# A change to a kernel

A Trainium2 kernel in Tile for eight cores. Each change is traced through the code before it is run; then its result is given, and at the end why.

## The reference

~~~python
import numpy as np
import jax
import jax.numpy as jnp
def _softmax(x, axis=-1):
    return jax.nn.softmax(x, axis=axis)
def _gelu(x):
    return jax.nn.gelu(x, approximate=True)
def _silu(x):
    return jax.nn.silu(x)
def _sigmoid(x):
    return jax.nn.sigmoid(x)
def _layernorm(x, axis=-1, eps=1e-05):
    m = jnp.mean(x, axis=axis, keepdims=True)
    v = jnp.var(x, axis=axis, keepdims=True)
    return (x - m) / jnp.sqrt(v + eps)
def _scatter_add(tgt, idx, src, axis=0):
    return tgt.at[idx].add(src)
def _segment_sum(src, seg, n):
    return jax.ops.segment_sum(src, seg, n)
kernel_name = 'mk_adaln_d1_jaxref_r8_cdbb3a'
def setup_float32(seed: int=0):
    np.random.seed(seed)
    _w = jnp.asarray
    def _L0_attn_setup():
        import jax, jax.numpy as jnp
        import numpy as np
        B, S, HID, QK, H = (2, 256, 256, 256, 16)
        DK, DV = (QK // H, HID // H)
        EPS = 1e-05
        key = jax.random.key(0)
        ks = jax.random.split(key, 8)
        sd = 1.0 / np.sqrt(HID)
        inp = {'x': jax.random.normal(ks[0], (B, S, HID), jnp.float32), 'wq': jax.random.normal(ks[1], (HID, QK), jnp.float32) * sd, 'bq': jnp.zeros((QK,), jnp.float32), 'wk': jax.random.normal(ks[2], (HID, QK), jnp.float32) * sd, 'bk': jnp.zeros((QK,), jnp.float32), 'wv': jax.random.normal(ks[3], (HID, HID), jnp.float32) * sd, 'bv': jnp.zeros((HID,), jnp.float32), 'wg': jax.random.normal(ks[4], (HID, HID), jnp.float32) * sd, 'bg': jnp.zeros((HID,), jnp.float32), 'wo': jax.random.normal(ks[5], (HID, HID), jnp.float32) * sd, 'bo': jnp.zeros((HID,), jnp.float32), 'gn_w': jnp.ones((HID,), jnp.float32), 'gn_b': jnp.zeros((HID,), jnp.float32), 'gamma': 1.0 - jnp.exp(jnp.linspace(-np.log(32.0), -np.log(512.0), H)).astype(jnp.float32)}
        return inp
    _L0_attn_in = _L0_attn_setup()
    def _L0_ffn_setup():
        import jax, jax.numpy as jnp
        import numpy as np
        NUM_EXPERTS = 8
        TOP_K = 2
        EMB = 256
        MLP = 512
        B, S = (4, 128)
        key = jax.random.key(0)
        ks = jax.random.split(key, 5)
        scale_x = 1.0
        return {'x': jax.random.normal(ks[0], (B, S, EMB), dtype=jnp.float32), 'gate_kernel': jax.random.normal(ks[1], (EMB, NUM_EXPERTS), dtype=jnp.float32) / np.sqrt(EMB), 'w0_kernel': jax.random.normal(ks[2], (NUM_EXPERTS, EMB, MLP), dtype=jnp.float32) / np.sqrt(EMB), 'w1_kernel': jax.random.normal(ks[3], (NUM_EXPERTS, EMB, MLP), dtype=jnp.float32) / np.sqrt(EMB), 'wo_kernel': jax.random.normal(ks[4], (NUM_EXPERTS, MLP, EMB), dtype=jnp.float32) / np.sqrt(MLP)}
    _L0_ffn_in = _L0_ffn_setup()
    _L0_c = _w((lambda *s: np.random.randn(*s).astype(np.float32) * 0.05)(4, 256))
    _L0_wmod = _w((lambda *s: np.random.randn(*s).astype(np.float32) * 0.05)(256, 6 * 256) * 256 ** (-0.5))
    _d = {'L0_attn_x': _L0_attn_in['x'], 'L0_attn_wq': _L0_attn_in['wq'], 'L0_attn_bq': _L0_attn_in['bq'], 'L0_attn_wk': _L0_attn_in['wk'], 'L0_attn_bk': _L0_attn_in['bk'], 'L0_attn_wv': _L0_attn_in['wv'], 'L0_attn_bv': _L0_attn_in['bv'], 'L0_attn_wg': _L0_attn_in['wg'], 'L0_attn_bg': _L0_attn_in['bg'], 'L0_attn_wo': _L0_attn_in['wo'], 'L0_attn_bo': _L0_attn_in['bo'], 'L0_attn_gn_w': _L0_attn_in['gn_w'], 'L0_attn_gn_b': _L0_attn_in['gn_b'], 'L0_attn_gamma': _L0_attn_in['gamma'], 'L0_ffn_gate_kernel': _L0_ffn_in['gate_kernel'], 'L0_ffn_w0_kernel': _L0_ffn_in['w0_kernel'], 'L0_ffn_w1_kernel': _L0_ffn_in['w1_kernel'], 'L0_ffn_wo_kernel': _L0_ffn_in['wo_kernel'], 'L0_c': _L0_c, 'L0_wmod': _L0_wmod}
    _x0 = _d['L0_attn_x']
    _d['L0_attn_x'] = jax.random.normal(jax.random.fold_in(jax.random.key(0), 1), (4, 512, 256), dtype=_x0.dtype)
    del _x0
    return _d
def reference_float32(L0_attn_x, L0_attn_wq, L0_attn_bq, L0_attn_wk, L0_attn_bk, L0_attn_wv, L0_attn_bv, L0_attn_wg, L0_attn_bg, L0_attn_wo, L0_attn_bo, L0_attn_gn_w, L0_attn_gn_b, L0_attn_gamma, L0_ffn_gate_kernel, L0_ffn_w0_kernel, L0_ffn_w1_kernel, L0_ffn_wo_kernel, L0_c, L0_wmod):
    def _L0_attn_ref(x, wq, bq, wk, bk, wv, bv, wg, bg, wo, bo, gn_w, gn_b, gamma):
        import jax, jax.numpy as jnp
        import numpy as np
        B, S, HID, QK, H = (2, 256, 256, 256, 16)
        DK, DV = (QK // H, HID // H)
        EPS = 1e-05
        b, s, hid = x.shape
        h = gamma.shape[0]
        dk = wq.shape[1] // h
        dv = hid // h
        q = (x @ wq + bq).reshape(b, s, h, dk).transpose(0, 2, 1, 3)
        k = (x @ wk + bk).reshape(b, s, h, dk).transpose(0, 2, 1, 3)
        v = (x @ wv + bv).reshape(b, s, h, dv).transpose(0, 2, 1, 3)
        idx = jnp.arange(s)
        diff = idx[:, None] - idx[None, :]
        expn = jnp.maximum(diff, 0).astype(x.dtype)
        dmask = jnp.where(diff >= 0, gamma[:, None, None] ** expn, 0.0)
        scores = jnp.einsum('bhnd,bhmd->bhnm', q, k) * dmask
        ret = jnp.einsum('bhnm,bhmv->bhnv', scores, v)
        mean = ret.mean(axis=(2, 3), keepdims=True)
        var = ((ret - mean) ** 2).mean(axis=(2, 3), keepdims=True)
        norm = (ret - mean) * jax.lax.rsqrt(var + EPS)
        norm = norm * gn_w.reshape(h, dv)[None, :, None, :] + gn_b.reshape(h, dv)[None, :, None, :]
        ro = norm.transpose(0, 2, 1, 3).reshape(b, s, hid)
        gate = jax.nn.silu(x @ wg + bg)
        out = gate * ro @ wo + bo
        return out
    def _L0_ffn_ref(x, gate_kernel, w0_kernel, w1_kernel, wo_kernel):
        import jax, jax.numpy as jnp
        import numpy as np
        NUM_EXPERTS = 8
        TOP_K = 2
        EMB = 256
        MLP = 512
        B, S = (4, 128)
        gate_logits = jnp.einsum('bsd,de->bse', x, gate_kernel)
        top_k_weights, top_k_indices = jax.lax.top_k(gate_logits, TOP_K)
        top_k_weights = jax.nn.softmax(top_k_weights.astype(jnp.float32), axis=-1).astype(x.dtype)
        one_hot = jax.nn.one_hot(top_k_indices, NUM_EXPERTS, dtype=x.dtype)
        combine = jnp.einsum('bsk,bske->bse', top_k_weights, one_hot)
        h0 = jnp.einsum('bsd,edm->bsem', x, w0_kernel)
        h1 = jnp.einsum('bsd,edm->bsem', x, w1_kernel)
        inter = jax.nn.silu(h0) * h1
        out = jnp.einsum('bse,bsem,emd->bsd', combine, inter, wo_kernel)
        return out
    x = L0_attn_x
    mod = (_silu(L0_c) @ L0_wmod).reshape(L0_c.shape[0], 6, 1, -1)
    sa, ca, ga, sb, cb, gb = (mod[:, 0], mod[:, 1], mod[:, 2], mod[:, 3], mod[:, 4], mod[:, 5])
    ga = (2 * (ga >= 0) - 1) * jnp.maximum(jnp.abs(ga), 0.25)
    gb = (2 * (gb >= 0) - 1) * jnp.maximum(jnp.abs(gb), 0.25)
    h = _layernorm(x, axis=-1) * (1 + ca) + sa
    x = x + ga * _L0_attn_ref(h, L0_attn_wq, L0_attn_bq, L0_attn_wk, L0_attn_bk, L0_attn_wv, L0_attn_bv, L0_attn_wg, L0_attn_bg, L0_attn_wo, L0_attn_bo, L0_attn_gn_w, L0_attn_gn_b, L0_attn_gamma)
    h = _layernorm(x, axis=-1) * (1 + cb) + sb
    x = x + gb * _L0_ffn_ref(h, L0_ffn_gate_kernel, L0_ffn_w0_kernel, L0_ffn_w1_kernel, L0_ffn_wo_kernel)
    return x
_drawn_inputs = setup_float32
def setup_float32(seed=0):
    import zlib
    import numpy as np
    out = dict(_drawn_inputs(seed))
    spreads = {'L0_attn_bq': (0.0, 0.45),
     'L0_attn_bk': (0.0, 0.39),
     'L0_attn_bv': (0.0, 0.381),
     'L0_attn_bg': (0.0, 0.438),
     'L0_attn_bo': (0.0, 0.286),
     'L0_attn_gn_w': (1.0, 0.2),
     'L0_attn_gn_b': (0.0, 0.416)}
    factors = {}
    for name, (base, spread) in spreads.items():
        noise = np.random.default_rng([zlib.crc32(name.encode()), seed]).standard_normal(out[name].shape)
        drawn = base * np.exp(spread * noise) if base else spread * noise
        out[name] = jnp.asarray(drawn.astype(out[name].dtype))
    for name, factor in factors.items():
        out[name] = (out[name] * factor).astype(out[name].dtype)
    return out
def setup_inputs():
    return {k: jnp.asarray(v).astype(jnp.bfloat16) for k, v in setup_float32(0).items()}
def reference(**inputs):
    out = reference_float32(**{k: v.astype(jnp.float32) for k, v in inputs.items()})
    return jax.tree.map(lambda v: v.astype(jnp.bfloat16), out)
~~~

## The kernel

This version passes the check below.

~~~python
import concourse.bass as bass
import concourse.tile as tile
from concourse import mybir
from concourse.libnrt import (
    PhysicalAddress,
    get_dma_mask_from_physical,
    logical_to_physical_core_id,
)
F32 = mybir.dt.float32
BF = mybir.dt.bfloat16
I32 = mybir.dt.int32
U32 = mybir.dt.uint32
ALU = mybir.AluOpType
ACT = mybir.ActivationFunctionType
ENG = mybir.EngineType
EPS = 1e-5
C = 96
def input_shard_spec():
    b = ("core_a", "core_b")
    spec = {"L0_attn_x": (b, None, None), "L0_c": (b, None)}
    for n in ("wq", "wk", "wv", "wg"):
        spec["L0_attn_" + n] = (None, "hbm")
    for n in ("bq", "bk", "bv", "bg", "gn_w", "gn_b", "gamma"):
        spec["L0_attn_" + n] = ("hbm",)
    return spec
def kernel(tc, ins, outs):
    nc = tc.nc
    A = {k.replace("L0_", "").replace("attn_", "").replace("ffn_", "f_"): v[:] for k, v in ins.items()}
    out = outs[0][:]
    pid = nc.partition_id()
    hh = pid % 2
    with (
        tc.sbuf_pool(name="cst", bufs=1) as cst,
        tc.sbuf_pool(name="wts", bufs=1) as wts,
        tc.sbuf_pool(name="act", bufs=1) as act,
        tc.sbuf_pool(name="rot", bufs=2) as rot,
    ):
        def wview(n):
            return A[n].rearrange("(k p) n -> p k n", p=128)
        GGr = act.tile([128, 2, 256], BF, name="GGr")
        abr = act.tile([128, 2], F32, name="abr")
        F = act.tile([128, 8, 512], BF, name="F")
        Fz = F[:].rearrange("p r n -> p (r n)").bitcast(U32)
        nc.vector.memset(Fz[:, 0:1024], 0)
        nc.gpsimd.memset(Fz[:, 1024:2048], 0)
        with tc.collective(replica_groups=[list(range(8))], shared_outs=[GGr[:], abr[:], F[:]], sems=4) as cc:
            with (
                tc.psum_pool(name="ps1", bufs=1) as ps1,
                tc.psum_pool(name="pp", bufs=3) as pp,
                tc.manual_schedule(),
            ):
                ps2cm = tc.psum_pool(name="ps2", bufs=1)
                ps2 = ps2cm.__enter__()
                growb = cst.tile([128, 8], BF, name="growb")
                cT = cst.tile([128, 2], BF, name="cT")
                nc.scalar.dma_start(cT[:], A["c"].rearrange("o (k p) -> p (o k)", p=128), allow_slow_non_contiguous=True)
                wmod = wts.tile([128, 2, 1536], BF, name="wmod")
                wmv = A["wmod"].rearrange("(k p) n -> p k n", p=128)
                nc.scalar.dma_start(wmod[:, :, 0:512], wmv[:, :, 0:512])
                xb = act.tile([128, 4, 256], BF, name="xb")
                xv = A["x"][0].rearrange("(t p) d -> p t d", p=128)
                for h in range(2):
                    nc.sync.dma_start(xb[:, 2 * h:2 * h + 2, :], xv[:, 2 * h:2 * h + 2, :])
                nc.sync.dma_start(growb[:], A["gamma"].partition_broadcast(128))
                wqT = wts.tile([128, 2, 128], BF, name="wqT")
                wkv = wts.tile([128, 2, 256], BF, name="wkv")
                wgT = wts.tile([128, 2, 128], BF, name="wgT")
                nc.sync.dma_start(wkv[:, :, 0:128], wview("wk"))
                nc.sync.dma_start(wqT[:], wview("wq"))
                nc.sync.dma_start(wkv[:, :, 128:256], wview("wv"))
                zr = cst.tile([128, 128], F32, name="zr")
                brow = cst.tile([128, 256], BF, name="brow")
                ones = cst.tile([128, 128], BF, name="ones")
                nc.vector.memset(ones[:], 1.0)
                nc.vector.memset(brow[:].bitcast(U32), 0)
                nc.sync.dma_start(brow[0:1, 0:128], A["bk"].rearrange("(o n) -> o n", o=1))
                nc.sync.dma_start(brow[0:1, 128:256], A["bv"].rearrange("(o n) -> o n", o=1))
                nc.sync.dma_start(wgT[:], wview("wg"))
                nc.sync.dma_start(wmod[:, :, 512:1536], wmv[:, :, 512:1536])
                wo = wts.tile([128, 2, 256], BF, name="wo")
                nc.sync.dma_start(wo[:, 0, :], A["wo"][bass.ds(hh * 128, 128), :])
                nc.sync.dma_start(wo[:, 1, :], A["wo"][bass.ds(128 - hh * 128, 128), :])
                xo = act.tile([128, 2, 256], BF, name="xo")
                nc.sync.dma_start(xo[:], A["x"][0, bass.ds(hh * 256, 256), :].rearrange("(t p) d -> p t d", p=128))
                w0 = wts.tile([128, 8, 2, 512], BF, name="w0")
                w1 = wts.tile([128, 8, 2, 512], BF, name="w1")
                w2 = wts.tile([128, 8, 4, 256], BF, name="w2")
                bob = cst.tile([128, 256], BF, name="bob")
                nc.vector.memset(bob[:].bitcast(U32), 0)
                gk = wts.tile([128, 2, 8], BF, name="gk")
                nc.sync.dma_start(bob[0:1, :], A["bo"].rearrange("(o n) -> o n", o=1))
                nc.sync.dma_start(gk[:], A["f_gate_kernel"].rearrange("(k p) n -> p k n", p=128))
                def wload(e):
                    nc.sync.dma_start(w0[:, e], A["f_w0_kernel"][e].rearrange("(k p) n -> p k n", p=128))
                    nc.sync.dma_start(w1[:, e], A["f_w1_kernel"][e].rearrange("(k p) n -> p k n", p=128))
                    nc.sync.dma_start(w2[:, e], A["f_wo_kernel"][e].rearrange("(k p) n -> p k n", p=128))
                for e in range(4):
                    wload(e)
                ident = cst.tile([128, 128], BF, name="ident")
                nc.vector.memset(ident[:], 1.0)
                cols = cst.tile([128, 6], BF, name="cols")
                colf = cst.tile([128, 6], F32, name="colf")
                gsrc = A["gamma"]
                def colload(i, n):
                    nc.gpsimd.dma_start(cols[:, i:i + 1], A[n].rearrange("(p o) -> p o", o=1), allow_slow_non_contiguous=True)
                colload(0, "bq")
                colload(1, "bk")
                nc.gpsimd.dma_start(cols[:, 2:3], bass.AP(gsrc.tensor, gsrc.offset, [[1, 8], [0, 16], [1, 1]]),
                                    allow_slow_non_contiguous=True)
                nc.gpsimd.affine_select(out=ident[:], in_=ident[:], pattern=[[1, 128]], compare_op=ALU.is_equal,
                                        fill=0.0, base=0, channel_multiplier=-1)
                ipar = cst.tile([128, 2], I32, name="ipar")
                nc.gpsimd.iota(ipar[:], pattern=[[0, 2]], base=0, channel_multiplier=1)
                mhalf = cst.tile([128, 2], F32, name="mhalf")
                nc.vector.memset(mhalf[:], -0.5)
                epsr = cst.tile([128, 1], F32, name="epsr")
                nc.vector.memset(epsr[:], 0.0)
                vb = act.tile([128, 4, 8 * 128 + 128], BF, name="vb")
                GG = act.tile([128, 2, 2, 256], BF, name="GG")
                ob = act.tile([128, 512], BF, name="ob")
                x1 = act.tile([128, 2, 256], F32, name="x1")
                D = cst.tile([128, 8, 128], BF, name="D")
                sc = cst.tile([128, 2], BF, name="sc")
                nc.scalar.activation(sc[:], cT[:], ACT.Silu)
                vbz = vb[:, 2:4, :].rearrange("p c n -> p (c n)").bitcast(F32)
                nc.scalar.activation(vbz, epsr[:, 0:1].to_broadcast([128, 1152]), ACT.Copy)
                def dscan(hs):
                    for h in range(hs.start, hs.stop):
                        nc.vector.tensor_tensor_scan(D[:, h, :], growb[:, h:h + 1].to_broadcast([128, 128]), ident[:], 0.0, ALU.mult, ALU.add)
                st = act.tile([128, 4, 6], F32, name="st")
                mv = act.tile([128, 4, 2], F32, name="mv")
                rs = act.tile([128, 4], F32, name="rs")
                xn = act.tile([128, 4, 256], BF, name="xn")
                def lnstat(t):
                    nc.vector.bn_stats(st[:, t, :], xb[:, t, :])
                    nc.vector.bn_aggr(mv[:, t, :], st[:, t, :])
                    if t % 2:
                        ts = slice(t - 1, t + 1)
                        nc.vector.tensor_scalar(rs[:, ts], mv[:, ts, 1], EPS, None, ALU.add)
                        nc.gpsimd.tensor_tensor(rs[:, ts], rs[:, ts], mhalf[:], ALU.pow)
                lnstat(0)
                lnstat(1)
                nc.gpsimd.memset(vb[:, 0:2, :].rearrange("p c n -> p (c n)").bitcast(U32), 0)
                nc.gpsimd.memset(zr[:], 0.0)
                nc.vector.tensor_scalar(ipar[:], ipar[:], 4, 1, ALU.logical_shift_right, ALU.bitwise_and)
                nc.vector.bn_stats(st[:, 2, :], xb[:, 2, :])
                nc.vector.bn_aggr(mv[:, 2, :], st[:, 2, :])
                mpar = cst.tile([128, 2], F32, name="mpar")
                bd = cst.tile([128, 128], BF, name="bd")
                bda = cst.tile([128, 128], F32, name="bda")
                tri = cst.tile([128, 128], BF, name="tri")
                itc = cst.tile([128, C], BF, name="itc")
                it8 = cst.tile([128, 8], U32, name="it8")
                scb = cst.tile([128, 2, 128], BF, name="scb")
                modc = cst.tile([128, 8], F32, name="modc")
                def sel(t, v):
                    nc.gpsimd.memset(t[:], v)
                    tv = t[:].rearrange("p (a b) -> p a b", b=16)
                    nc.gpsimd.affine_select(out=tv, in_=tv, pattern=[[-16, 8], [0, 16]], compare_op=ALU.is_ge,
                                            fill=0.0, base=0, channel_multiplier=1)
                    nc.gpsimd.affine_select(out=tv, in_=tv, pattern=[[16, 8], [0, 16]], compare_op=ALU.is_ge,
                                            fill=0.0, base=15, channel_multiplier=-1)
                def vdiag(c):
                    return vb[:, c, 0:8 * 144].rearrange("p (h x) -> p h x", x=144)[:, :, 0:16]
                dk8 = D[:, :, 127]
                Dq = cst.tile([128, 128], F32, name="Dq")
                g128 = Dq[:, 127:128]
                bqe = cst.tile([128, 2], F32, name="bqe")
                hT = act.tile([128, 2, 512], BF, name="hT")
                qeo = act.tile([128, 2, 512], BF, name="qeo")
                qd = act.tile([128, 512], BF, name="qd")
                kT = act.tile([128, 512], BF, name="kT")
                kd = act.tile([128, 3, 128], BF, name="kd")
                sb_ = act.tile([128, 3, 128], BF, name="sb_")
                st2 = act.tile([128, 4, 6], F32, name="st2")
                gab = act.tile([128, 512], F32, name="gab")
                gsg = act.tile([128, 512], F32, name="gsg")
                wos = wts.tile([128, 2, 256], BF, name="wos")
                bog = act.tile([128, 256], BF, name="bog")
                pr = ps1.tile([128, 512], F32, name="pr")
                am = [rot.tile([128, 8, 128], BF, name="am%d" % c, tag="am") for c in range(4)]
                s3 = [rot.tile([128, 512], BF, name="s3%d" % c, tag="s3") for c in range(3)]
                hs_ = [slice(0, 256), slice(256, 512)]
                def warm(n):
                    for i in range(n):
                        nc.tensor.matmul(pr[:, 0:256].rearrange("p (a n) -> p a n", a=2), ones[:],
                                         ones[:].unsqueeze(1).to_broadcast([128, 2, 128]), start=True, stop=True)
                def modcols(j0, offs):
                    pm = pp.tile([128, 4], F32, name="pm%d" % j0, tag="pp")
                    for j, off in enumerate(offs):
                        for k in range(2):
                            nc.tensor.matmul(pm[:, j:j + 1], wmod[:, k, off:off + 128], sc[:, k:k + 1],
                                             start=(k == 0), stop=(k == 1))
                    return pm
                def modcols_evac(j0, pm):
                    nc.vector.tensor_copy(modc[:, j0:j0 + 2], pm[:, 0:2])
                    nc.vector.tensor_scalar_add(modc[:, j0 + 2:j0 + 4], pm[:, 2:4], 1.0)
                def norm(h):
                    for u in (2 * h, 2 * h + 1):
                        nc.vector.tensor_scalar(xn[:, u, :], xb[:, u, :], mv[:, u, 0:1], rs[:, u:u + 1], ALU.subtract, ALU.mult)
                def transp(h):
                    pt = pp.tile([128, 2, 256], BF, name="pt%d" % h, tag="pp")
                    for k in range(2):
                        for t in range(2):
                            nc.tensor.transpose(pt[:, k, t * 128:(t + 1) * 128], xn[:, 2 * h + t, k * 128:(k + 1) * 128], ident[:])
                    for k in range(2):
                        nc.scalar.activation(hT[:, k, hs_[h]], pt[:, k, :], ACT.Identity, bias=modc[:, k:k + 1], scale=modc[:, 2 + k:3 + k])
                def projk(h):
                    pk = pp.tile([128, 256], F32, name="pk%d" % h, tag="pp")
                    for k in range(2):
                        nc.tensor.matmul(pk[:], wkv[:, k, 0:128], hT[:, k, hs_[h]], start=(k == 0), stop=(k == 1))
                    nc.vector.tensor_scalar(kT[:, hs_[h]], pk[:], colf[:, 1:2], None, ALU.add)
                def projq(h):
                    pq = pp.tile([128, 256], F32, name="pq%d" % h, tag="pp")
                    for k in range(2):
                        nc.tensor.matmul(pq[:], wqT[:, k, :], hT[:, k, hs_[h]], start=(k == 0), stop=(k == 1))
                    for par in range(2):
                        nc.scalar.activation(qeo[:, par, hs_[h]], pq[:], ACT.Identity, bias=bqe[:, par:par + 1], scale=mpar[:, par:par + 1])
                    return pq
                def qdec(h, pq):
                    n0 = 1 - h
                    nc.vector.scalar_tensor_tensor(qd[:, h * 256 + n0 * 128:h * 256 + 256].rearrange("p (c n) -> p c n", n=128),
                                                   pq[:, n0 * 128:256].rearrange("p (c n) -> p c n", n=128),
                                                   colf[:, 0:1], Dq[:].unsqueeze(1).to_broadcast([128, 2 - n0, 128]), ALU.add, ALU.mult)
                def projkv(c):
                    pkv = pp.tile([128, 256], F32, name="pkv%d" % c, tag="pp")
                    o = 0 if c < 3 else 128
                    for k in range(2):
                        nc.tensor.matmul(pkv[:, o:256], hT[:, k, c * 128:(c + 1) * 128], wkv[:, k, o:256], start=(k == 0), stop=False)
                    nc.tensor.matmul(pkv[:, o:256], ones[:], brow[:, o:256], start=False, stop=True)
                    nc.scalar.activation(vdiag(c), pkv[:, 128:256].rearrange("p (h x) -> p h x", x=16), ACT.Copy)
                    if c < 3:
                        nc.vector.tensor_tensor(kd[:, c, :].rearrange("p (h x) -> p h x", x=16), pkv[:, 0:128].rearrange("p (h x) -> p h x", x=16),
                                                dk8.unsqueeze(2).to_broadcast([128, 8, 16]), ALU.mult)
                def projg(h):
                    pg = pp.tile([128, 256], F32, name="pg%d" % h, tag="pp")
                    for k in range(2):
                        nc.tensor.matmul(pg[:], wgT[:, k, :], hT[:, k, hs_[h]], start=(k == 0), stop=(k == 1))
                    nc.scalar.activation(GG[:, h, 1, :], pg[:], ACT.Silu, bias=colf[:, 3:4])
                def state(c):
                    pu = pp.tile([128, 128], F32, name="pu%d" % c, tag="pp")
                    nc.tensor.matmul(pu[:], kd[:, c, :], vdiag(c), start=True, stop=True)
                    if c == 0:
                        nc.vector.tensor_tensor(sb_[:, 0, :], pu[:], bd[:], ALU.mult)
                    else:
                        um = rot.tile([128, 128], F32, name="um")
                        nc.vector.tensor_tensor(um[:], pu[:], bd[:], ALU.mult)
                        nc.vector.scalar_tensor_tensor(sb_[:, c, :], sb_[:, c - 1, :], g128, um[:], ALU.mult, ALU.add)
                def scores(c):
                    cs = slice(c * 128, (c + 1) * 128)
                    pA = ps2.tile([128, 2, 512], F32, name="psA%d" % c, tag="sA")
                    pB = ps2.tile([128, 2, 512], F32, name="psB%d" % c, tag="sB")
                    for i in range(4):
                        r = slice(32 * i, 32 * i + 32)
                        nc.tensor.matmul((pA, pB)[i // 2][:, i % 2, 0:256].rearrange("p (a n) -> p a n", a=2), kT[r, cs], qeo[r, :, cs], start=True, stop=True,
                                         tile_position=(32 * i, 0))
                    return pA, pB
                def maskA(c, pA):
                    nc.vector.tensor_tensor(am[c][:, 0:4, :].rearrange("p (i a) n -> p i (a n)", a=2), pA[:, :, 0:256],
                                            D[:, 0:4, :].rearrange("p (i a) n -> p i (a n)", a=2), ALU.mult)
                def maskB(c, pB):
                    if c == 3:
                        nc.vector.tensor_tensor(am[c][:, 4:8, :].rearrange("p (i a) n -> p i (a n)", a=2), pB[:, :, 0:256],
                                                D[:, 4:8, :].rearrange("p (i a) n -> p i (a n)", a=2), ALU.mult)
                    else:
                        nc.scalar.activation(s3[c][:].rearrange("p (i m) -> p i m", i=2), pB[:, :, 0:256], ACT.Copy)
                        nc.gpsimd.tensor_tensor(am[c][:, 4:8, :].rearrange("p a n -> p (a n)"), s3[c][:], D[:, 4:8, :].rearrange("p a n -> p (a n)"), ALU.mult)
                def score(c):
                    pA, pB = scores(c)
                    maskA(c, pA)
                    maskB(c, pB)
                def retn(c):
                    cs = slice(c * 128, (c + 1) * 128)
                    if c:
                        nc.tensor.matmul(pr[:, cs], sb_[:, c - 1, :], qd[:, cs], start=True, stop=False)
                    for h in range(8):
                        nc.tensor.matmul(pr[:, cs], vb[:, c, h * 128:(h + 1) * 128], am[c][:, h, :], start=(c == 0 and h == 0), stop=(h == 7))
                    nc.vector.bn_stats(st2[:, c, :], pr[:, cs])
                def sqmean(a, b):
                    s3v = st2[:, a:b, :].rearrange("p c (h s) -> p (c h) s", s=3)
                    nc.vector.scalar_tensor_tensor(s3v[:, :, 0], s3v[:, :, 1], 64.0, s3v[:, :, 1], ALU.mult, ALU.mult)
                    if a == 0:
                        nc.vector.tensor_scalar(st2[:, 0, 0:1], st2[:, 0, 0:1], 512.0 * EPS, None, ALU.add)
                def gprod(a, b):
                    h = a // 2
                    g = slice(a % 2 * 128, a % 2 * 128 + (b - a) * 128)
                    nc.vector.tensor_tensor(GG[:, h, 0, g], pr[:, a * 128:b * 128], GG[:, h, 1, g], ALU.mult)
                def modrow(g):
                    gs = slice(g * 256, g * 256 + 256)
                    off = (512, 1280)[g]
                    pgm = pp.tile([128, 256], F32, name="pgm%d" % g, tag="pp")
                    for k in range(2):
                        nc.tensor.matmul(pgm[:], scb[:, k, :], wmod[:, k, off:off + 256], start=(k == 0), stop=(k == 1))
                    nc.scalar.activation(gab[:, gs], pgm[:], ACT.Abs, scale=2.0)
                    return pgm
                def modrow_evac(g, pgm, part=None):
                    gs = slice(g * 256, g * 256 + 256)
                    if part != 1:
                        nc.vector.tensor_scalar(gsg[:, gs], pgm[:], 0.0, 0.5, ALU.is_ge, ALU.subtract)
                    if part != 0:
                        nc.vector.scalar_tensor_tensor(gab[:, gs], gab[:, gs], 0.5, gsg[:, gs], ALU.max, ALU.mult)
                warm(12)
                modcols_evac(0, modcols(0, (0, 128, 256, 384)))
                warm(4)
                norm(0)
                nc.vector.tensor_copy(mpar[:, 1:2], ipar[:, 0:1])
                nc.vector.tensor_copy(colf[:, 0:3], cols[:, 0:3])
                lnstat(3)
                nc.vector.tensor_scalar(mpar[:, 0:1], mpar[:, 1:2], -1.0, 1.0, ALU.mult, ALU.add)
                nc.vector.tensor_scalar(bqe[:], mpar[:], colf[:, 0:1], None, ALU.mult)
                colload(3, "bg")
                colload(4, "gn_w")
                colload(5, "gn_b")
                transp(0)
                dscan(slice(0, 4))
                norm(1)
                warm(5)
                projk(0)
                pq0 = projq(0)
                nc.vector.tensor_tensor_scan(Dq[:], colf[:, 2:3].to_broadcast([128, 128]), zr[:], 1.0, ALU.mult, ALU.add)
                transp(1)
                qdec(0, pq0)
                dscan(slice(4, 8))
                score(0)
                warm(2)
                nc.vector.tensor_copy(scb[:], sc[:].unsqueeze(2).to_broadcast([128, 2, 128]))
                projk(1)
                pq1 = projq(1)
                projkv(0)
                warm(3)
                nc.vector.tensor_copy(colf[:, 3:6], cols[:, 3:6])
                sel(bd, 1.0)
                qdec(1, pq1)
                score(1)
                projkv(1)
                nc.scalar.activation(bda[:], bd[:], ACT.Copy, scale=1.0 / 8192.0)
                state(0)
                retn(0)
                pgm0 = modrow(0)
                projkv(2)
                score(2)
                projkv(3)
                state(1)
                retn(1)
                state(2)
                pA3, pB3 = scores(3)
                projg(0)
                nc.gpsimd.iota(it8[:], pattern=[[1, 8]], base=0, channel_multiplier=0, allow_small_or_imprecise_dtypes=True)
                nc.gpsimd.iota(itc[:], pattern=[[1, C]], base=1, channel_multiplier=0, allow_small_or_imprecise_dtypes=True)
                nc.gpsimd.memset(tri[:], 1.0)
                nc.gpsimd.affine_select(out=tri[:], in_=tri[:], pattern=[[1, 128]], compare_op=ALU.is_ge,
                                        fill=0.0, base=0, channel_multiplier=-1)
                nc.gpsimd.memset(bog[:].bitcast(U32), 0)
                maskA(3, pA3)
                retn(2)
                projg(1)
                maskB(3, pB3)
                gprod(0, 2)
                pm4 = modcols(4, (768, 896, 1024, 1152))
                pgm1 = modrow(1)
                ps2cm.__exit__(None, None, None)
                ps3cm = tc.psum_pool(name="ps3", bufs=1)
                ps3 = ps3cm.__enter__()
                pas = [ps3.tile([128, 256], F32, name="pa%d" % t)[:] for t in range(2)]
                pxt = [ps3.tile([128, 256], F32, name="pxt%d" % k)[:] for k in range(2)]
                kbs = [slice(0, 128), slice(128, 256)]
                sqmean(0, 3)
                modrow_evac(0, pgm0, 0)
                retn(3)
                sqmean(3, 4)
                gprod(2, 4)
                modcols_evac(4, pm4)
                pst = pp.tile([128, 24], F32, name="pst", tag="pp")
                nc.tensor.matmul(pst[:], bda[:], st2[:].rearrange("p c s -> p (c s)"), start=True, stop=True)
                for t in range(2):
                    nc.tensor.matmul(pas[t], ident[:], xo[:, t, :], start=True, stop=False)
                for k in range(2):
                    for t in range(2):
                        nc.tensor.matmul(pxt[k][:, kbs[t]], xo[:, t, kbs[k]], ident[:], start=(t == 0), stop=False)
                warm(4)
                ab = act.tile([128, 4], F32, name="ab")
                gm = act.tile([128, 3], F32, name="gm")
                def pair(dst, src, sem):
                    for arm in tc.SwitchCoreId([ENG.Pool]):
                        peer = arm.logical ^ 1
                        pp_ = logical_to_physical_core_id(peer, arm.node_id_4)
                        pa = PhysicalAddress.from_phys(pp_, node_id=arm.node_id_4)
                        mask = get_dma_mask_from_physical(arm.pa.phys, pp_)
                        cc.remote_dma(dst, src(peer % 2), remote_sem=sem, pid=pa.pnc, routing_id=pa.rid, dma_engine_mask=mask)
                        if sem is cc.sems[3]:
                            for sm, d in ((cc.sems[0], GGr), (sem, abr)):
                                cc.wait_inc(sm, bin(mask).count("1"), acquire=[d[:]])
                pair(GGr[:], lambda q: GG[:, q, :, :], cc.sems[0])
                nc.vector.tensor_reduce(gm[:], pst[:].rearrange("p (c s) -> p s c", s=3), mybir.AxisListType.X, ALU.add)
                nc.vector.scalar_tensor_tensor(ab[:, 3:4], gm[:, 1:2], -4096.0, gm[:, 1:2], ALU.mult, ALU.mult)
                nc.vector.scalar_tensor_tensor(ab[:, 2:3], gm[:, 0:1], gm[:, 2:3], ab[:, 3:4], ALU.add, ALU.add)
                nc.gpsimd.tensor_tensor(ab[:, 2:3], ab[:, 2:3], mhalf[:, 0:1], ALU.pow)
                gks = wts.tile([128, 2, 8], BF, name="gks")
                sbb = wts.tile([128, 2, 128], BF, name="sbb")
                rc = act.tile([128, 2, 8], F32, name="rc")
                nc.vector.tensor_scalar(ab[:, 3:4], gm[:, 1:2], -64.0, None, ALU.mult)
                modrow_evac(0, pgm0, 1)
                nc.vector.tensor_tensor(gks[:], gk[:], modc[:, 6:8].unsqueeze(2).to_broadcast([128, 2, 8]), ALU.mult)
                nc.vector.tensor_tensor(ab[:, 0:1], ab[:, 2:3], colf[:, 4:5], ALU.mult)
                nc.vector.scalar_tensor_tensor(ab[:, 1:2], ab[:, 3:4], ab[:, 0:1], colf[:, 5:6], ALU.mult, ALU.add)
                pair(abr[:], lambda q: ab[:, 0:2], cc.sems[3])
                for j in range(2):
                    nc.gpsimd.tensor_tensor(wos[:, j, :], wo[:, j, :], gab[:, 0:256], ALU.mult)
                nc.vector.tensor_copy(sbb[:], modc[:, 4:6].unsqueeze(2).to_broadcast([128, 2, 128]))
                nc.vector.tensor_tensor(bog[0:1, :], bob[0:1, :], gab[0:1, 0:256], ALU.mult)
                prc = pp.tile([128, 2, 8], F32, name="prc", tag="pp")
                for k in range(2):
                    nc.tensor.matmul(prc[:, 0, :], ones[:], gks[:, k, :], start=(k == 0), stop=(k == 1))
                for k in range(2):
                    nc.tensor.matmul(prc[:, 1, :], sbb[:, k, :], gk[:, k, :], start=(k == 0), stop=(k == 1))
                warm(6)
                Gn = act.tile([128, 2, 256], BF, name="Gn")
                gb_ = act.tile([128, 2, 256], BF, name="gb")
                GGf = GG[:].rearrange("p h j n -> p (h j n)")
                def gnorm(i, raw, gate, v):
                    nc.vector.tensor_scalar(gb_[:, i, :], gate, v[:, 1:2], None, ALU.mult)
                    nc.vector.scalar_tensor_tensor(Gn[:, i, :], raw, v[:, 0:1], gb_[:, i, :], ALU.mult, ALU.add)
                gnorm(0, GGf[:, bass.ds(hh * 512, 256)], GGf[:, bass.ds(hh * 512 + 256, 256)], ab)
                for t in range(2):
                    nc.tensor.matmul(pas[t], ones[:], bog[:], start=False, stop=False)
                for k in range(2):
                    nc.tensor.matmul(pxt[k].rearrange("p (a n) -> p a n", a=2), bog[:, kbs[k]],
                                     ones[:].unsqueeze(1).to_broadcast([128, 2, 128]), start=False, stop=False)
                nc.vector.tensor_copy(rc[:], prc[:])
                nc.gpsimd.memset(w0[0:1, 4:8, 0, 0:1], 0.0)
                for e in range(4, 8):
                    wload(e)
                pl = pp.tile([128, 2, 8], F32, name="pl", tag="pp")
                st3 = act.tile([128, 2, 6], F32, name="st3")
                mv3 = act.tile([128, 2, 2], F32, name="mv3")
                rs3 = act.tile([128, 2], F32, name="rs3")
                nmr = act.tile([128, 2], F32, name="nmr")
                xn2 = act.tile([128, 2, 256], BF, name="xn2")
                x1T = act.tile([128, 2, 256], BF, name="x1T")
                lg = act.tile([128, 2, 8], F32, name="lg")
                mc = act.tile([128, 2, 8], F32, name="mc")
                for t in range(2):
                    nc.tensor.matmul(pas[t], Gn[:, 0, kbs[t]], wos[:, 0, :], start=False, stop=False)
                for k in range(2):
                    nc.tensor.matmul(pxt[k], wos[:, 0, kbs[k]], Gn[:, 0, :], start=False, stop=False)
                gnorm(1, GGr[:, 0, :], GGr[:, 1, :], abr)
                for t in range(2):
                    nc.tensor.matmul(pas[t], Gn[:, 1, kbs[t]], wos[:, 1, :], start=False, stop=True)
                    nc.vector.bn_stats(st3[:, t, :], pas[t])
                for k in range(2):
                    nc.tensor.matmul(pxt[k], wos[:, 1, kbs[k]], Gn[:, 1, :], start=False, stop=True)
                    nc.scalar.activation(x1T[:, k, :], pxt[k], ACT.Copy)
                for t in range(2):
                    nc.scalar.activation(x1[:, t, :], pas[t], ACT.Copy)
                for t in range(2):
                    nc.vector.bn_aggr(mv3[:, t, :], st3[:, t, :])
                nc.vector.tensor_scalar(rs3[:], mv3[:, :, 1], EPS, None, ALU.add)
                nc.gpsimd.tensor_tensor(rs3[:], rs3[:], mhalf[:], ALU.pow)
                nc.vector.tensor_tensor(mc[:], rc[:, 0:1, :].to_broadcast([128, 2, 8]), mv3[:, :, 0:1].to_broadcast([128, 2, 8]), ALU.mult)
                warm(2)
                modrow_evac(1, pgm1, 0)
                for t in range(2):
                    for k in range(2):
                        nc.tensor.matmul(pl[:, t, :], x1T[:, k, kbs[t]], gks[:, k, :], start=(k == 0), stop=(k == 1))
                nc.vector.tensor_tensor(lg[:], pl[:], mc[:], ALU.subtract)
                nc.vector.tensor_tensor(lg[:], lg[:], rs3[:].unsqueeze(2).to_broadcast([128, 2, 8]), ALU.mult)
                nc.vector.tensor_tensor(lg[:], lg[:], rc[:, 1:2, :].to_broadcast([128, 2, 8]), ALU.add)
                nc.gpsimd.tensor_tensor(nmr[:], mv3[:, :, 0], rs3[:], ALU.mult)
                nc.gpsimd.tensor_scalar(nmr[:], nmr[:], -1.0, None, ALU.mult)
                for t in range(2):
                    nc.scalar.activation(xn2[:, t, :], pas[t], ACT.Identity, bias=nmr[:, t:t + 1], scale=rs3[:, t:t + 1])
                warm(9)
                m8 = act.tile([128, 2, 8], F32, name="m8")
                i8 = act.tile([128, 2, 8], U32, name="i8")
                for t in range(2):
                    nc.vector.max(m8[:, t, :], lg[:, t, :])
                for t in range(2):
                    nc.vector.max_index(i8[:, t, :], m8[:, t, :], lg[:, t, :])
                eq = act.tile([128, 2, 2, 8], BF, name="eq")
                nc.vector.tensor_tensor(eq[:], it8[:].unsqueeze(1).unsqueeze(1).to_broadcast([128, 2, 2, 8]),
                                        i8[:, :, 0:2].unsqueeze(3).to_broadcast([128, 2, 2, 8]), ALU.is_equal)
                psr = pp.tile([128, 2, 8], F32, name="psr", tag="pp")
                for j in range(2):
                    nc.tensor.matmul(psr[:, 0, :], tri[:], eq[:, 0, j, :], start=(j == 0), stop=(j == 1))
                for j in range(2):
                    nc.tensor.matmul(psr[:, 1, :], ones[:], eq[:, 0, j, :], start=(j == 0), stop=False)
                    nc.tensor.matmul(psr[:, 1, :], tri[:], eq[:, 1, j, :], start=False, stop=(j == 1))
                sel = act.tile([128, 2, 8], BF, name="sel")
                nc.vector.tensor_tensor(sel[:], eq[:, :, 0, :], eq[:, :, 1, :], ALU.add)
                warm(6)
                cnt = act.tile([128, 1], I32, name="cnt")
                xgm = act.tile([128, 1], F32, name="xgm")
                dm = act.tile([128, 2], F32, name="dm")
                nc.vector.tensor_tensor(dm[:], m8[:, :, 0], m8[:, :, 1], ALU.subtract)
                th = act.tile([128, 2], F32, name="th")
                nc.scalar.activation(th[:], dm[:], ACT.Tanh, scale=0.5)
                slot = act.tile([128, 2, 8], BF, name="slot")
                nc.vector.tensor_tensor(slot[:], psr[:], sel[:], ALU.mult)
                nc.vector.tensor_reduce(xgm[:], psr[:, 1, :], mybir.AxisListType.X, ALU.max)
                nc.vector.tensor_copy(cnt[:], xgm[:])
                ps3cm.__exit__(None, None, None)
            with (
                tc.psum_pool(name="pq", bufs=2) as pq,
                tc.manual_schedule(),
            ):
                h2T = act.tile([128, 2, 256], BF, name="h2T")
                P = act.tile([128, 2, 8, C], BF, name="P")
                Pw = act.tile([128, 2, 8, C], BF, name="Pw")
                comb = act.tile([128, 2, 8], F32, name="comb")
                w12 = act.tile([128, 2, 2], F32, name="w12")
                eqw = act.tile([128, 2, 2, 8], F32, name="eqw")
                def pbuild(a, b):
                    for t in range(2):
                        nc.vector.tensor_tensor(P[:, t, a:b, :], itc[:].unsqueeze(1).to_broadcast([128, b - a, C]),
                                                slot[:, t, a:b].unsqueeze(2).to_broadcast([128, b - a, C]), ALU.is_equal)
                def weights():
                    nc.vector.tensor_scalar(w12[:, :, 0], th[:], 0.5, 0.5, ALU.mult, ALU.add)
                    nc.vector.tensor_scalar(w12[:, :, 1], th[:], -0.5, 0.5, ALU.mult, ALU.add)
                    nc.vector.tensor_tensor(eqw[:].rearrange("p t j e -> p (t j) e"), eq[:].rearrange("p t j e -> p (t j) e"),
                                            w12[:].rearrange("p t j -> p (t j)").unsqueeze(2).to_broadcast([128, 4, 8]), ALU.mult)
                    nc.vector.tensor_tensor(comb[:], eqw[:, :, 0, :], eqw[:, :, 1, :], ALU.add)
                def pwbuild(g):
                    for t in range(2):
                        nc.gpsimd.tensor_tensor(Pw[:, t, 4 * g:4 * g + 4, :], P[:, t, 4 * g:4 * g + 4, :],
                                                comb[:, t, 4 * g:4 * g + 4].unsqueeze(2).to_broadcast([128, 4, C]), ALU.mult)
                xgT = act.tile([128, 2, 8, C], BF, name="xgT")
                PT = act.tile([C, 8, 256], BF, name="PT")
                po = [pq.tile([128, 256], F32, name="po%d" % t, tag="o") for t in range(2)]
                ysb = act.tile([C, 8, 256], BF, name="ysb")
                inters = {}
                ys = {}
                def gath(a, b):
                    es = slice(a, b)
                    for k, tag in ((0, "a"), (1, "b")):
                        pg_ = pq.tile([128, b - a, C], F32, name="pg%d%d" % (a, k), tag=tag)
                        for t in range(2):
                            nc.tensor.matmul(pg_[:], xn2[:, t, k * 128:(k + 1) * 128], P[:, t, es, :], start=(t == 0), stop=(t == 1))
                        for u, w in (((0, 1), (1, b - a)) if a == 0 else ((0, b - a),)):
                            if k == 0:
                                nc.scalar.activation(xgT[:, k, a + u:a + w, :], pg_[:, u:w, :], ACT.Identity, bias=modc[:, 4 + k:5 + k], scale=modc[:, 6 + k:7 + k])
                            else:
                                nc.vector.tensor_scalar(xgT[:, k, a + u:a + w, :], pg_[:, u:w, :], modc[:, 6 + k:7 + k], modc[:, 4 + k:5 + k], ALU.mult, ALU.add)
                def ptr(g):
                    ptt = pq.tile([C, 4, 256], BF, name="ptt%d" % g, tag="y")
                    for j in range(4):
                        for t in range(2):
                            nc.tensor.transpose(ptt[:, j, t * 128:(t + 1) * 128], Pw[:, t, 4 * g + j, :], ident[:])
                    nc.scalar.activation(PT[:, 4 * g:4 * g + 4, :], ptt[:], ACT.Copy)
                def ffn(e):
                    p0 = pq.tile([128, 4, C], F32, name="p0%d" % e, tag="a")
                    p1 = pq.tile([128, 4, C], F32, name="p1%d" % e, tag="b")
                    for w, p in ((w0, p0), (w1, p1)):
                        for m in range(4):
                            for k in range(2):
                                nc.tensor.matmul(p[:, m, :], w[:, e, k, m * 128:(m + 1) * 128], xgT[:, k, e, :], start=(k == 0), stop=(k == 1))
                    s0 = rot.tile([128, 4, C], BF, name="s0%d" % e, tag="s0")
                    nc.scalar.activation(s0[:], p0[:], ACT.Silu)
                    inters[e] = rot.tile([128, 4, C], BF, name="in%d" % e, tag="inter")
                    nc.vector.tensor_tensor(inters[e][:], p1[:], s0[:], ALU.mult)
                def yout(e):
                    py = pq.tile([C, 256], F32, name="py%d" % e, tag="y")
                    for m in range(4):
                        nc.tensor.matmul(py[:], inters[e][:, m, :], w2[:, e, m, :], start=(m == 0), stop=(m == 3))
                    ys[e] = ysb[:, e, :]
                    nc.vector.tensor_tensor(ys[e], py[:], gab[0:C, 256:512], ALU.mult)
                def cmb(e):
                    for t in range(2):
                        nc.tensor.matmul(po[t][:], PT[:, e, t * 128:(t + 1) * 128], ys[e], start=(e == 0), stop=(e == 7))
                def overflow():
                    with tc.If(nv > C, preferred_fallthrough_block=False):
                        cov = act.tile([128, 2, 8], F32, name="cov")
                        nc.vector.tensor_scalar(cov[:], slot[:], float(C) + 0.5, None, ALU.is_ge)
                        nc.vector.tensor_tensor(cov[:], cov[:], comb[:], ALU.mult)
                        for t in range(2):
                            pt2 = pq.tile([128, 2, 128], BF, name="pt2%d" % t, tag="y")
                            for k in range(2):
                                nc.tensor.transpose(pt2[:, k, :], xn2[:, t, k * 128:(k + 1) * 128], ident[:])
                            for k in range(2):
                                nc.vector.tensor_scalar(h2T[:, k, t * 128:(t + 1) * 128], pt2[:, k, :], modc[:, 6 + k:7 + k], modc[:, 4 + k:5 + k], ALU.mult, ALU.add)
                        with tc.For_i(0, 8) as e:
                            inter = rot.tile([128, 4, 256], BF, name="fint", tag="fint")
                            for m in range(4):
                                p0 = pq.tile([128, 256], F32, name="fp0%d" % m, tag="a")
                                p1 = pq.tile([128, 256], F32, name="fp1%d" % m, tag="b")
                                for w, p in ((w0, p0), (w1, p1)):
                                    for k in range(2):
                                        nc.tensor.matmul(p[:], w[:, bass.ds(e, 1), k, m * 128:(m + 1) * 128].rearrange("p o n -> p (o n)"), h2T[:, k, :],
                                                         start=(k == 0), stop=(k == 1))
                                s0 = rot.tile([128, 256], BF, name="fs0%d" % m, tag="fs0")
                                nc.scalar.activation(s0[:], p0[:], ACT.Silu)
                                nc.vector.tensor_tensor(inter[:, m, :], p1[:], s0[:], ALU.mult)
                            for t in range(2):
                                py = pq.tile([128, 256], F32, name="fpy%d" % t, tag="y")
                                for m in range(4):
                                    nc.tensor.matmul(py[:], inter[:, m, t * 128:(t + 1) * 128], w2[:, bass.ds(e, 1), m, :].rearrange("p o n -> p (o n)"),
                                                     start=(m == 0), stop=(m == 3))
                                yg = rot.tile([128, 256], F32, name="fyg%d" % t, tag="fyg")
                                nc.vector.tensor_tensor(yg[:], py[:], gab[:, 256:512], ALU.mult)
                                nc.vector.scalar_tensor_tensor(x1[:, t, :], yg[:], cov[:, t, bass.ds(e, 1)], x1[:, t, :], ALU.mult, ALU.add)
                pbuild(0, 2)
                gath(0, 2)
                pbuild(2, 5)
                nv = nc.values_load(cnt[127:128, 0:1], min_val=0, max_val=256)
                ffn(0)
                gath(2, 5)
                weights()
                pwbuild(0)
                ffn(1)
                pbuild(5, 8)
                gath(5, 8)
                pwbuild(1)
                modrow_evac(1, pgm1, 1)
                yout(0)
                ffn(2)
                yout(1)
                ptr(0)
                ffn(3)
                yout(2)
                cmb(0)
                ffn(4)
                yout(3)
                ptr(1)
                cmb(1)
                cmb(2)
                for e in range(5, 8):
                    ffn(e)
                    yout(e - 1)
                    cmb(e - 2)
                yout(7)
                cmb(6)
                overflow()
                cmb(7)
                for t in range(2):
                    nc.vector.tensor_tensor(ob[:, t * 256:(t + 1) * 256], po[t][:], x1[:, t, :], ALU.add)
            for arm in tc.SwitchCoreId([ENG.Pool]):
                me = arm.logical % 8
                root = arm.logical - me
                def m_of(r):
                    return get_dma_mask_from_physical(logical_to_physical_core_id(root + r, arm.node_id_4),
                                                      logical_to_physical_core_id(root, arm.node_id_4))
                pa = PhysicalAddress.from_phys(logical_to_physical_core_id(root, arm.node_id_4), node_id=arm.node_id_4)
                for t in range(2):
                    cc.remote_dma(F[:, me, t * 256:(t + 1) * 256], ob[:, t * 256:(t + 1) * 256], remote_sem=cc.sems[1 + t], pid=pa.pnc, routing_id=pa.rid, dma_engine_mask=m_of(me))
                if me == 0:
                    for t in range(2):
                        cc.wait_inc(cc.sems[1 + t], sum(bin(m_of(r)).count("1") for r in range(8)), acquire=[F[:, :, t * 256:(t + 1) * 256]])
        ov = out.rearrange("b s d -> (b s) d").rearrange("(r t p) d -> p t r d", t=2, p=128)
        for t in range(2):
            for h in range(2):
                (nc.sync if h else nc.scalar).dma_start(ov[:, t, 4 * h:4 * h + 4], F[:, 4 * h:4 * h + 4, t * 256:(t + 1) * 256])
~~~

## The check

Each version is built for the chip and then run in the instruction-level simulator with its race detector on. The run must end, and the outputs must be finite and agree with the reference within bounds. A version can fail by a data race, a semaphore race, a deadlock, NaN or inf, wrong values, a read of memory that it has not written, or a refusal by the build. The simulator fills memory that was never written with NaN and refuses most reads of bytes that still belong to an earlier tile. Tile gives a tile its slot at its first write; tiles of one tag take their slots in the order in which the code first writes them, while other ready work may be reordered; a deadlock over slots is found when the kernel is built. The race detector takes semaphore waits and drains, with what follows from them, as order. Queue order serves between TensorE's matmuls and transposes, except in the row-tile case below; on another engine it does not order a compute instruction's write after an earlier compute instruction's read, whatever the distance. It also counts as data races, when nothing orders them, two engines on one PSUM bank and 32-partition quadrant, reads included; two matmuls from different row tiles of one tiling mode into one bank and quadrant; and two Pool instructions in which different Q7 cores both read or both write the same 16 partitions, the cores being counted from each operand's start partition. A wait on an engine's compute instruction covers its earlier compute instructions. Most reads of SBUF or PSUM bytes last written under another tensor's name are refused, padding included.

## Change 1, to the kernel above

~~~diff
--- before.py
+++ after.py
@@ -519,10 +519,10 @@
                     nc.vector.tensor_tensor(eqw[:].rearrange("p t j e -> p (t j) e"), eq[:].rearrange("p t j e -> p (t j) e"),
                                             w12[:].rearrange("p t j -> p (t j)").unsqueeze(2).to_broadcast([128, 4, 8]), ALU.mult)
                     nc.vector.tensor_tensor(comb[:], eqw[:, :, 0, :], eqw[:, :, 1, :], ALU.add)
-                def pwbuild(g):
+                def pwbuild(a, b):
                     for t in range(2):
-                        nc.gpsimd.tensor_tensor(Pw[:, t, 4 * g:4 * g + 4, :], P[:, t, 4 * g:4 * g + 4, :],
-                                                comb[:, t, 4 * g:4 * g + 4].unsqueeze(2).to_broadcast([128, 4, C]), ALU.mult)
+                        nc.gpsimd.tensor_tensor(Pw[:, t, a:b, :], P[:, t, a:b, :],
+                                                comb[:, t, a:b].unsqueeze(2).to_broadcast([128, b - a, C]), ALU.mult)
                 xgT = act.tile([128, 2, 8, C], BF, name="xgT")
                 PT = act.tile([C, 8, 256], BF, name="PT")
                 po = [pq.tile([128, 256], F32, name="po%d" % t, tag="o") for t in range(2)]
@@ -604,28 +604,28 @@
                 ffn(0)
                 gath(2, 5)
                 weights()
-                pwbuild(0)
+                modrow_evac(1, pgm1, 1)
                 ffn(1)
+                yout(0)
+                pwbuild(0, 4)
                 pbuild(5, 8)
-                gath(5, 8)
-                pwbuild(1)
-                modrow_evac(1, pgm1, 1)
-                yout(0)
                 ffn(2)
                 yout(1)
-                ptr(0)
+                gath(5, 8)
+                pwbuild(4, 8)
                 ffn(3)
                 yout(2)
-                cmb(0)
+                ptr(0)
                 ffn(4)
                 yout(3)
+                cmb(0)
+                cmb(1)
                 ptr(1)
-                cmb(1)
-                cmb(2)
                 for e in range(5, 8):
                     ffn(e)
                     yout(e - 1)
-                    cmb(e - 2)
+                    cmb(e - 3)
+                cmb(5)
                 yout(7)
                 cmb(6)
                 overflow()
~~~

### Trace

1. The diff, hunk by hunk.
 - `pwbuild(g)` becomes `pwbuild(a, b)`. It touches SBUF tiles `Pw`, `P` and `comb`, index range `a:b`.
 - `modrow_evac(1, pgm1, 1)` moves up, to right after `weights()`. It touches `gab[:, 256:512]` and `gsg[:, 256:512]`.
 - `yout(0)` moves to right after `ffn(1)`; `pwbuild(0, 4)` and `pbuild(5, 8)` follow it. These touch tag "y", `ysb`, `Pw`, `P`.
 - `gath(5, 8)` and `pwbuild(4, 8)` move after `yout(1)`. These touch tags "a" and "b", and `xgT`.
 - `ptr(0)` moves after `yout(2)`; `cmb(0)` and `cmb(1)` sit between `yout(3)` and `ptr(1)`. These touch tag "y", `PT`, and `po` (tag "o").
 - The loop calls `cmb(e - 3)` instead of `cmb(e - 2)`, with `cmb(5)` after it.

2. Are the new `pwbuild` operands legal? Both calls have b - a = 4, so `Pw[:, t, 0:4, :]` and `Pw[:, t, 4:8, :]` are the old slices for g = 0 and 1, and the broadcast is again `[128, 4, C]`. All operands are SBUF, so the Pool engine's lack of a PSUM port does not matter. Each starts at partition 0, so a Q7 core works on its own 16 partitions in both instructions. No call with the old single argument remains. The instructions are the same; only their position differs.

3. Does `pwbuild` read unwritten bytes? The first call reads P experts 0..3, written by `pbuild(0, 2)` and `pbuild(2, 5)`, both earlier. The second reads experts 4..7: 4 from `pbuild(2, 5)`, 5..7 from `pbuild(5, 8)`, which stands before `ffn(2)`. `comb` is written in `weights()`, ahead of both. `pbuild(5, 8)` writes slices 5:8 while Pool may still be reading 0:4, and those bytes do not overlap. Closed by the index ranges.

4. `modrow_evac` part 1: `if part != 0` runs only `scalar_tensor_tensor(gab[:, gs], gab[:, gs], 0.5, gsg[:, gs], ALU.max, ALU.mult)`. Its inputs are `gab` from the ACT `Abs` in `modrow(1)` and `gsg` from `modrow_evac(1, pgm1, 0)`, both in the first block. Could it touch `pgm1`, whose pool has closed? The only read of `pgm` is under `part != 1`, so no. The Pool reads for `wos` use columns 0:256. The move cannot expose a stale scale.

5. Expert inputs. `xgT` for experts 0,1 comes from `gath(0, 2)`, for 2..4 from `gath(2, 5)`, and for 5..7 from `gath(5, 8)`. `ffn(2)` now runs before `gath(5, 8)`; does it need it? It reads `xgT[:, k, 2, :]`, from `gath(2, 5)`, which precedes `ffn(1)`. `ffn(5)` follows `gath(5, 8)` by two experts. `gath(5, 8)` reads `P[:, t, 5:8, :]`, built before `ffn(2)`.

6. Tag "inter", two slots in `rot`. `inters[2]` takes the slot of `inters[0]`, whose last reader `yout(0)` now precedes `ffn(2)`. `inters[3]` follows `yout(1)`, and `inters[4]` follows `yout(2)`. In the loop: `inters[5]` follows `yout(3)`; e=6 writes `inters[6]` after `yout(4)`; e=7 writes `inters[7]` after `yout(5)`. No first write is placed ahead of the read that must free its slot. Tag "s0" is consumed inside the same `ffn`.

7. PSUM tags "a" and "b", two banks each. First-write order on "a": pg00, p00, pg20, p01, p02, pg50, p03, p04... The write of pg50 needs the slot of p01, freed by the Silu of `ffn(1)`; p03 needs p02's slot, freed by the Silu of `ffn(2)`. On "b", pg51 needs p11, freed by the multiply in `ffn(1)`. Largest tile: 4 × 96 × 4 = 1536 bytes, one bank. Can the engines block each other? PE order is ffn(1), yout(0), ffn(2), yout(1), gath(5,8), ffn(3). DVE order is ffn(1) multiply, yout(0), pbuild(5,8), ffn(2) multiply, yout(1), gath evacuation, ffn(3) multiply. ACT follows the same sequence. Each wait points to an earlier item, so no cycle forms.

8. Tag "y", two banks. Order: py0, py1, py2, ptt0, py3, ptt1, py4, py5, py6, py7, with slots 0,1,0,1,... py2 waits for the DVE read of py0; ptt0 waits for that of py1; py3 for py2; ptt1 for the ACT copy of ptt0; py4 for py3; py5 for the copy of ptt1. All evacuations sit right behind their writers. `ptt` is 4 × 256 × 2 = 2048 bytes, exactly one bank. `Pw` for `ptr(0)` and `ptr(1)` was made in step 3. A freed slot passes to PE only after the reader is done, so two engines do not meet in one bank.

9. Accumulation into `po`. Calls: 0, 1, then 2, 3, 4 in the loop, then 5, 6, 7. Each expert appears once; `start=(e == 0)` comes first, `stop=(e == 7)` last. Might another group's start flag clear these bits? The Trainium skill says first_mm clears the bits of a whole 2 KiB bank on the quadrants written; po0 and po1 have one bank each, under a tag no one else uses. So the partial sums survive.

10. Operands of `cmb`: `cmb(0)`, `cmb(1)` need PT 0:4 (from `ptr(0)`) and `ysb` 0,1: present. `cmb(2)` and `cmb(3)` use the same PT half, with `yout(2)` and `yout(3)` done. `cmb(4)` at e=7 uses PT from `ptr(1)` and `ysb[:, 4]` from e=5. `cmb(5)` follows `yout(5)` of e=6; `cmb(6)` follows `yout(6)`; `cmb(7)` follows `yout(7)`. The sum order is 0..7 as before, so the rounding is unchanged.

11. Overflow branch: at its entry every `ffn` and `yout` is issued, `cmb(6)` precedes it and `cmb(7)` follows. Its PSUM tiles use "a", "b" and "y", whose earlier users have finished readers. No manual semaphore or remote DMA is in the diff; Tile derives the waits for moved instructions from their accesses.

12. Weighing. No fault was found in definitions before use, slot order, PSUM groups or engine order. The riskiest new access is `cmb(4)` against the later `ptr(1)`; `ptr(1)` stands before the loop, while `cmb(4)` is reached at e=7. Next is `yout(0)` reading `gab`, closed by the moved `modrow_evac`. The forecast is that the check is passed.

Verdict before the run: it passes the check (chance of passing: 95 in 100).

### Result

The version passed the check.

## Why change 1 passed

A near version gave wrong values:

~~~text
AssertionError: relative error 5.718572e-02 > 2e-2
assert 0.0571857190399589 < 0.02
~~~

From that version to this one:

~~~diff
--- before.py
+++ after.py
@@ -605,4 +605,5 @@
                 gath(2, 5)
                 weights()
+                modrow_evac(1, pgm1, 1)
                 ffn(1)
                 yout(0)
@@ -613,5 +614,4 @@
                 gath(5, 8)
                 pwbuild(4, 8)
-                modrow_evac(1, pgm1, 1)
                 ffn(3)
                 yout(2)
~~~

The place most easily broken is the scale that `yout` reads. `yout(0)` multiplies by `gab[0:C, 256:512]`, and change 1 moves it to right after `ffn(1)`. Until `modrow_evac(1, pgm1, 1)` has run, those columns hold only `Abs` with `scale=2.0` from `modrow(1)`: initialised and finite, but without `ALU.max` with 0.5 and without the signed half from `gsg`. The line after `weights()` finishes them before `ffn(1)` and both early youts, so the version passes.

The near version had that line only after `pwbuild(4, 8)`, behind `yout(0)` and `yout(1)`. Tile derives dependencies from accesses in code order, so it keeps those two reads ahead of the later write as a write after read. That gives no race and no unwritten read. Experts 0 and 1 get the raw scale, while experts 2 to 7 get the right one. This matches the message: finite output, relative error 5.718572e-02 against 2e-2. The message names no tile; the two hunks differ in nothing else. The deciding rule, that the finishing write must stand before the first `yout`, comes from the code.

The rest of the order holds: each `cmb` follows its `ptr` and `yout`, and the slots of tags "a", "b", "y" and "inter" are released by earlier items.

On a chip. No chip run of this version is shown, and a pass in the simulator leaves that open.

The trace in hindsight. Step 12 decided it: it has "`yout(0)` reading `gab`", the read that the near version left too early, closed by the moved `modrow_evac`. The recounts agree: two slots per tag, pg50 taking p01's bank, ptt1 taking ptt0's, 1536 and 2048 bytes, and `cmb` running 0 to 7 once each. Step 12 ranks `cmb(4)` above the `gab` read, but closes both with the right lines. The pass settles, for the simulator, the doubts on slot cycles and on the later `gath(5, 8)`. The overflow branch is checked by order only; whether a run enters it is not shown.

To carry over. When a consumer is moved earlier, find every in-place update of the buffers it reads and check that the last one still stands before it; a half-finished buffer can give finite wrong values with no race.
